# A change to a kernel

A Trainium2 kernel in Tile for eight cores. Each change is traced through the code before it is run; then its result is given, and at the end why.

## The inputs

From the reference program:

~~~python
kernel_name = 'mk_sandwich_d1_jaxref_r8_21e0ab'
~~~

The reference program's inputs, by name, type and shape, before any split over the cores:

~~~text
L0_attn_x: bfloat16 [4, 1024, 128]
L0_attn_Wq: bfloat16 [128, 128]
L0_attn_bq: bfloat16 [128]
L0_attn_Wk: bfloat16 [128, 128]
L0_attn_bk: bfloat16 [128]
L0_attn_Wv: bfloat16 [128, 128]
L0_attn_bv: bfloat16 [128]
L0_attn_Wo: bfloat16 [128, 128]
L0_attn_bo: bfloat16 [128]
L0_ffn_Wq: bfloat16 [128, 128]
L0_ffn_bq: bfloat16 [128]
L0_ffn_Wk: bfloat16 [128, 128]
L0_ffn_bk: bfloat16 [128]
L0_ffn_Wv: bfloat16 [128, 128]
L0_ffn_bv: bfloat16 [128]
L0_ffn_Wo: bfloat16 [128, 128]
L0_ffn_bo: bfloat16 [128]
L0_ffn_ln1_g: bfloat16 [128]
L0_ffn_ln1_b: bfloat16 [128]
L0_ffn_ln2_g: bfloat16 [128]
L0_ffn_ln2_b: bfloat16 [128]
L0_ffn_gate_w: bfloat16 [128, 8]
L0_ffn_gate_b: bfloat16 [8]
L0_ffn_W1: bfloat16 [8, 128, 512]
L0_ffn_b1: bfloat16 [8, 512]
L0_ffn_W2: bfloat16 [8, 512, 128]
L0_ffn_b2: bfloat16 [8, 128]
~~~

## The kernel

This version passes the check below. Parts that the changes do not touch are left out, as marked.

~~~python
import contextlib
import math
import ml_dtypes
import numpy as np
import concourse.bass as bass
from concourse import mybir
F32 = mybir.dt.float32
BF16 = mybir.dt.bfloat16
ALU = mybir.AluOpType
ACTF = mybir.ActivationFunctionType
ET = mybir.EngineType
I32 = mybir.dt.int32
GROUPS = [list(range(8))]
NB = 2
T = 1024
NQ = 256
KT = 8
H = 16
DH = 8
NE = 8
EPS = 1e-5
NEG = -1.0e30
SAFE = 75.0
EXCH = 4.0
SCALE = 1.0 / math.sqrt(DH)
def input_shard_spec():
    return {"L0_attn_x": ("core_a", None, None)}
def _tables():
    bf = ml_dtypes.bfloat16
    perm = np.zeros((4, 128, 160), np.float32)
    pos = np.ones((4, 4, T), np.float32)
    for r in range(4):
        own = [i for i in range(128) if i % 4 == r]
        order = own + [i for i in range(128) if i % 4 != r]
        for j, i in enumerate(order):
            perm[r, i, j] = 1.0
            for u in range(32):
                perm[r, j, 128 + u] = 0.0 if i <= 4 * u + r else NEG
        for kt in range(KT):
            for j, i in enumerate(order):
                p = 128 * kt + i
                pos[r, 0, kt * 128 + j] = -(p // 64) * 64
                pos[r, 1, kt * 128 + j] = -(p % 64)
    pk = np.zeros((4, 128, 2, T), np.float32)
    for h in range(8):
        for i in range(3):
            for w in range(2):
                pk[:, 16 * h + 8 + 2 * i + w, :, :] = pos[:, w, None, :]
        pk[:, 16 * h + 14, :, :] = 1.0
    aug = np.zeros((3, 256), np.float32)
# ... lines 51 to 81 left out
def kernel(tc, ins, outs):
# ... lines 83 to 85 left out
    A = lambda n: ins["L0_attn_" + n]
# ... lines 87 to 94 left out
    AX = mybir.AxisListType.X
    with contextlib.ExitStack() as es:
        cp = es.enter_context(tc.sbuf_pool(name="const", bufs=1))
        wp = es.enter_context(tc.sbuf_pool(name="work", bufs=2))
        sm = es.enter_context(tc.sbuf_pool(name="small", bufs=4))
        pp = es.enter_context(tc.sbuf_pool(name="probs", bufs=5))
        ps = es.enter_context(tc.psum_pool(name="ps", bufs=3))
# ... lines 102 to 104 left out
        done = {("v", "a", 0, 3)}
        class Chain:
            def __init__(self, gen=None, keys=(), eager=0):
                self.gen, self.keys, self.ct, self.eager = gen, set(keys), 0.0, eager
        class Clk:
            now = 0.0
            dve = 0.0
            pe = 0.0
            cur = Chain()
            forced = False
        ck = Clk()
        side = []
        def spend(c, dve=False):
            ch = ck.cur
            t = max(ch.ct, ck.now)
            if dve:
                t = max(t, ck.dve)
                ck.dve = t + c
            ch.ct = t + c
        def run(ch):
            prev, ck.cur = ck.cur, ch
            try:
                next(ch.gen)
            except StopIteration:
                side.remove(ch)
            ck.cur = prev
        def step_side():
            for ch in list(side):
                while ch in side and (ch.eager > 0 or ch.ct <= ck.now + 0.35):
                    ch.eager -= 1
                    run(ch)
        def drain_to(key):
            for _ in range(200):
                if key in done:
                    return
                ch = next(c for c in side if key in c.keys)
                ck.forced = True
                run(ch)
                ck.forced = False
                if ck.cur.gen is None:
                    ck.now = max(ck.now, ch.ct)
        class Timed:
            def __init__(self, eng, cost, dve):
                self.eng, self.cost, self.dve = eng, cost, dve
            def __getattr__(self, name):
                fn = getattr(self.eng, name)
                if name in ("partition_id", "snap"):
                    return fn
                def call(*a, **k):
                    ap = k.get("in_", None) if "reduce" in name else k.get("out", None)
                    if ap is None:
                        ap = a[1] if "reduce" in name else a[0]
                    spend(self.cost(name, ap), self.dve)
                    return fn(*a, **k)
                return call
        def vcost(name, ap):
            if name == "bn_stats":
                return 0.21
            if name == "bn_aggr":
                return 0.08
            n = ap.free_size()
            return (66 + (n / 2 if n > 1024 or (n == 1024 and name == "tensor_tensor") else n)) / 960 + 0.03
        def gcost(name, ap):
            return 0.75 + 0.16 * ap.free_size() if ap.free_size() <= 16 else 0.5 + ap.free_size() * 0.002
        V_, GT = Timed(nc.vector, vcost, True), Timed(nc.gpsimd, gcost, False)
        G_, P_, A_ = nc.gpsimd, nc.tensor, nc.scalar
        def pe(c):
            ck.pe = max(ck.pe, ck.now) + c
            spend(c + 0.3)
        def S(name="s"):
            return ps.tile([128, 1024], F32, tag="s", name=name)
        def M(name="m"):
            return pm.tile([128, 512], F32, tag="m", name=name)
        def Mb(name="mb"):
            return pm.tile([128, 1024], BF16, tag="m", name=name)
        def newacc():
            return pa.tile([128, 512], F32, tag="acc", name="acc")
        def accv(t):
            return t[:, 0:288].rearrange("p (q h c) -> p q h c", q=2, h=H)
        xt = [cp.tile([128, KT, 128], BF16, name=f"xt{b}") for b in range(NB)]
        def load_x(eng, b, hh):
            eng.dma_start(out=xt[b][:, 4 * hh : 4 * hh + 4, :],
                          in_=x[b, 512 * hh : 512 * hh + 512, :].rearrange("(k p) d -> p k d", p=128))
        warm = cp.tile([128, 8], F32, name="warm")
        zt = cp.tile([128, 512], BF16, name="zt")
        posr = cp.tile([128, T], BF16, name="posr")
        augK = cp.tile([128, 2, 8, 16], BF16, name="augK")
        augQ = cp.tile([128, 2, 8, 16], BF16, name="augQ")
        V_.memset(warm[:], 1.0)
        brow = {l: cp.tile([1, 2, 8, 16], BF16, name="brow" + l) for l in "af"}
        V_.memset(zt[:], 0.0)
        V_.memset(brow["a"][:], 0.0)
        V_.memset(augK[:], 0.0)
        V_.memset(augQ[:], 0.0)
        V_.memset(posr[:], 0.0)
        V_.memset(brow["f"][:], 0.0)
        A_.activation(out=warm[:, 0:1], in_=warm[:, 1:2], func=ACTF.Sqrt)
        hot = newacc()
        def heat(n):
            for _ in range(n):
                P_.matmul(hot[:, 256:512], lhsT=zt[:, 0:128], rhs=zt[:, 0:256], start=True, stop=True, skip_group_check=True)
        load_x(nc.sync, 0, 0)
        pid_s = nc.sync.partition_id()
        r_s = nc.sync.snap(pid_s % 4)
        perm = cp.tile([128, 160], BF16, name="perm")
        nc.sync.dma_start(out=perm[:], in_=perm_d[bass.ds(r_s, 1), :, :].rearrange("a p f -> (a p) f"))
        nc.sync.dma_start(out=posr[0:4, :], in_=pos_d[bass.ds(r_s, 1), :, :].rearrange("a p f -> (a p) f"))
        load_x(nc.sync, 0, 1)
        wr = {l + n: cp.tile([128, 128], BF16, name=l + n) for l in "af" for n in ("Wq", "Wk", "Wv", "Wo")}
        cb = cp.tile([128, 768], BF16, name="cb")
        cf = cp.tile([128, 20], F32, name="cf")
        A_.dma_start(out=wr["aWk"][:], in_=A("Wk")[:, :])
        A_.dma_start(out=wr["aWq"][:], in_=A("Wq")[:, :])
        A_.dma_start(out=cf[:], in_=cf_d[:, :])
        A_.dma_start(out=cb[:], in_=cb_d[:, :])
        G_.dma_start(out=brow["a"][:, :, :, 0:8], in_=A("bk")[:].rearrange("(o g h d) -> o g h d", o=1, g=2, h=8))
        G_.dma_start(out=augK[0:3, :, :, :].rearrange("p g h s -> p (g h s)"), in_=aug_d[:, :])
        G_.dma_start(out=augK[3:4, :, :, 0:8], in_=A("bk")[:].rearrange("(o g h d) -> o g h d", o=1, g=2, h=8))
        G_.dma_start(out=augQ[3:4, :, :, 0:8], in_=A("bq")[:].rearrange("(o g h d) -> o g h d", o=1, g=2, h=8))
        G_.dma_start(out=wr["aWv"][:], in_=A("Wv")[:, :])
        pid_v = V_.partition_id()
        g4_v = V_.snap((pid_v // 4) * 4)
        load_x(nc.sync, 1, 0)
        load_x(nc.sync, 1, 1)
        PK = cp.tile([128, 2, T], BF16, name="PK")
        nc.sync.dma_start(out=PK[:], in_=pk_d[bass.ds(r_s, 1), :, :, :].rearrange("a p g t -> (a p) g t"))
        nc.sync.dma_start(out=wr["aWo"][:], in_=A("Wo")[:, :])
        rows = cp.tile([8, 128], BF16, name="rows")
# ... lines 233 to 236 left out
        def load_bc(n, v):
            t = cp.tile([128, 128], BF16, name="bc" + n)
            nc.sync.dma_start(out=t[:], in_=v[:].unsqueeze(0).to_broadcast((128, 128)))
            bcs[n] = t
        nc.sync.dma_start(out=brow["f"][:, :, :, 0:8], in_=Fi("bk")[:].rearrange("(o g h d) -> o g h d", o=1, g=2, h=8))
        load_bc("abo", A("bo"))
        xo = [cp.tile([128, 2, 128], BF16, name=f"xo{b}") for b in range(NB)]
# ... lines 244 to 251 left out
            load_bc(n, v)
        gb = cp.tile([128, NE], BF16, name="gb")
        nc.sync.dma_start(out=gb[:], in_=Fi("gate_b")[:].unsqueeze(0).to_broadcast((128, NE)))
        gw = cp.tile([128, NE], BF16, name="gw")
        nc.sync.dma_start(out=gw[:], in_=Fi("gate_w")[:, :])
        b2 = cp.tile([NE, 128], BF16, name="b2")
        nc.sync.dma_start(out=b2[:], in_=Fi("b2")[:, :])
        b1r = cp.tile([32, 128], BF16, name="b1r")
        nc.sync.dma_start(out=b1r[:], in_=Fi("b1")[:, :].rearrange("e (f p) -> (e f) p", p=128))
        w1 = cp.tile([128, NE, 512], BF16, name="w1")
        nc.sync.dma_start(out=w1[:], in_=Fi("W1")[:, :, :].rearrange("e d f -> d e f"))
        w2 = cp.tile([128, NE, 4, 128], BF16, name="w2")
        nc.sync.dma_start(out=w2[:], in_=Fi("W2")[:, :, :].rearrange("e (f p) d -> p e f d", p=128))
        ident = cb[:, 0:128]
        negm = perm[:, 128:160]
        wpad = {l + n: cp.tile([128, 2, 8, 16], BF16, name=f"{l}{n}p") for l in "af" for n in ("Wq", "Wk")}
        maskf = cp.tile([128, 8, 128], BF16, name="maskf")
        Qms = [cp.tile([128, 2, 8, NQ], BF16, name=f"Qm{b}") for b in range(NB)]
        mhalf = cp.tile([128, 8], F32, name="mhalf")
        ebase = cp.tile([128, 16], F32, name="ebase")
        Mexp = cp.tile([128, 2, 8, 16], BF16, name="Mexp")
        V = [[cp.tile([128, KT, H, 9], BF16, name=f"V{l}{b}") for b in range(NB)] for l in range(2)]
        Pd = {k: cp.tile([128, H, 128], BF16, name=f"Pd{k}") for k in (1, 2, 3)}
        for n in ("aWk", "aWq"):
            V_.memset(wpad[n][:], 0.0)
        G_.memset(mhalf[:], -0.5)
        G_.memset(ebase[:], math.e)
        quart = cp.tile([128, 2], F32, name="quart")
        G_.memset(quart[:], 0.25)
        ones = cp.tile([128, 1], BF16, name="ones")
        G_.memset(ones[:], 1.0)
        G_.tensor_copy(maskf[:], cf[:, 3:11].unsqueeze(2).to_broadcast((128, 8, 128)))
        G_.memset(V[0][0][:, :, :, 8:9], 1.0)
        def pad_w(n):
            V_.tensor_copy(wpad[n][:, :, :, 0:8], wr[n][:].rearrange("p (g h d) -> p g h d", g=2, h=8))
        def stats(src, n):
            st = sm.tile([128, 8, 6], F32, tag="st", name="st")
            mv = sm.tile([128, 8, 2], F32, tag="mv", name="mv")
            for i in range(n):
                V_.bn_stats(out=st[:, i, :], in_=src(i))
            for i in range(n):
                V_.bn_aggr(out=mv[:, i, :], in_=st[:, i, :])
            return mv
        def rstd(mv, n, act=False):
            ve = sm.tile([128, 8], F32, tag="ve", name="ve")
            V_.tensor_scalar(out=ve[:, 0:n], in0=mv[:, 0:n, 1], scalar1=EPS, scalar2=None, op0=ALU.add)
            rs = sm.tile([128, 8], F32, tag="rs", name="rs")
            if act:
                sd = sm.tile([128, 8], F32, tag="sd", name="sd")
                A_.activation(out=sd[:, 0:n], in_=ve[:, 0:n], func=ACTF.Sqrt)
                V_.reciprocal(rs[:, 0:n], sd[:, 0:n])
            else:
                GT.tensor_tensor(out=rs[:, 0:n], in0=ve[:, 0:n], in1=mhalf[:, 0:n], op=ALU.pow)
            return rs
        def norm(dst, src, mv, rs, i, eng=None):
            (eng or V_).tensor_scalar(out=dst, in0=src, scalar1=mv[:, i, 0:1], scalar2=rs[:, i : i + 1], op0=ALU.subtract, op1=ALU.mult)
        def bc2(t):
            return t[:].unsqueeze(1).to_broadcast((128, 2, 128))
        def flat(t):
            return t[:].rearrange("p g h s -> p (g h s)")
        class St:
            pass
        def new_state(l, b):
            s = St()
            s.l, s.b = l, b
            s.Kp = wp.tile([128, 2, T], BF16, tag="Kp", name="Kp")
            s.qp = wp.tile([128, 2, NQ], BF16, tag="qp", name="qp")
            s.Qm = Qms[b]
            s.V = V["af".index(l)][b]
            return s
        def mm_k(s, dst, g, kT, c0, n, stop_aug=False):
            P_.matmul(dst, lhsT=flat(wpad[s.l + "Wk"])[:, 128 * g : 128 * g + 128], rhs=kT[:, c0 : c0 + n],
                      start=True, stop=s.l == "f", skip_group_check=True)
            if s.l == "a":
                P_.matmul(dst, lhsT=flat(augK)[:, 128 * g : 128 * g + 128], rhs=posr[:, c0 : c0 + n], start=False, stop=True,
                          skip_group_check=True)
        def ev_k(s, eng, src, g, c0, n):
            o = s.Kp[:, g, c0 : c0 + n]
            if s.l == "f":
                V_.tensor_scalar(out=o, in0=src, scalar1=kbf[:, g : g + 1], scalar2=None, op0=ALU.add)
            elif eng is A_:
                A_.activation(out=o, in_=src, func=ACTF.Copy)
            else:
                eng.tensor_copy(o, src)
        def mm_q(s, dst, g, qT, c0, n, first):
            P_.matmul(dst, lhsT=flat(wpad[s.l + "Wq"])[:, 128 * g : 128 * g + 128], rhs=qT, start=first, stop=s.l == "f",
                      skip_group_check=True)
            if s.l == "a":
                P_.matmul(dst, lhsT=flat(augQ)[:, 128 * g : 128 * g + 128], rhs=posr[:, 0:n], start=False, stop=True,
                          skip_group_check=True)
        def ev_q(s, src, g, c0, n):
            b = cf[:, g : g + 1] if s.l == "a" else qbf[:, g : g + 1]
            V_.tensor_scalar(out=s.qp[:, g, c0 : c0 + n], in0=src, scalar1=SCALE, scalar2=b, op0=ALU.mult, op1=ALU.add)
        def mask_q(s, g, c0, n):
            for c in range(c0, c0 + n, 128):
                V_.tensor_tensor(out=s.Qm[:, g, :, c : c + 128], in0=s.qp[:, g, c : c + 128].unsqueeze(1).to_broadcast((128, 8, 128)),
                                 in1=maskf[:], op=ALU.mult)
        def scatter_q(s):
            for h in range(8):
                nc.sync.dma_start(out=s.Qm[16 * h : 16 * h + 16, :, h, :], in_=s.qp[16 * h : 16 * h + 16, :, :])
        def mm_v(s, dst, kT, kts):
            for i, kt in enumerate(kts):
                P_.matmul(dst[:, 128 * i : 128 * i + 128], lhsT=kT[:, 128 * kt : 128 * kt + 128], rhs=wr[s.l + "Wv"][:],
                          start=(i % 4 == 0), stop=True, skip_group_check=True)
        def ev_v(s, src, kts):
            n = len(kts)
            V_.tensor_copy(s.V[:, kts[0] : kts[0] + n, :, 0:8], src[:, 0 : 128 * n].rearrange("p (k h d) -> p k h d", k=n, h=H))
        kbm = {}
        def kbound(l):
            wk, br = flat(wpad[l + "Wk"]), brow[l][:].rearrange("p g h s -> p (g h s)")
            V_.tensor_scalar(out=br, in0=br, scalar1=1.0 / math.sqrt(128.0), scalar2=None, op0=ALU.mult)
            yield
            gp = S("gram") if l == "a" else M("gram")
            for g in range(2):
                c = slice(128 * g, 128 * g + 128)
                P_.matmul(gp[:, c], lhsT=wk[:, c], rhs=wk[:, c], start=g == 0, stop=False, skip_group_check=True)
                P_.matmul(gp[:, c], lhsT=br[:, c], rhs=br[:, c], start=False, stop=True, skip_group_check=True)
            pe(0.3)
            gm = wp.tile([128, 2, 128], BF16, tag="gm", name="gm")
            V_.tensor_tensor(out=gm[:], in0=gp[:, 0:256].rearrange("p (g c) -> p g c", g=2),
                             in1=cb[:, 640:768].unsqueeze(1).to_broadcast((128, 2, 128)), op=ALU.mult)
            yield
            hp = gp if l == "a" else M("gram2")
            for g in range(2):
                P_.matmul(hp[:, 128 * g : 128 * g + 128], lhsT=gm[:, g, :], rhs=gm[:, g, :], start=g == 0, stop=True,
                          skip_group_check=True)
            pe(0.15)
            r = sm.tile([128, 2], F32, tag="r", name="r")
            hs = wp.tile([128, 2, 128], F32, tag="hs", name="hs")
            if l == "a":
                for g in range(2):
                    A_.activation(out=hs[:, g, :], in_=hp[:, 128 * g : 128 * g + 128], func=ACTF.Square, accum_out=r[:, g : g + 1])
            else:
                hc = wp.tile([128, 2, 128], F32, tag="hc", name="hc")
                V_.tensor_copy(hc[:], hp[:, 0:256].rearrange("p (g c) -> p g c", g=2))
                V_.tensor_tensor(out=hs[:], in0=hc[:], in1=hc[:], op=ALU.mult)
                V_.reduce_sum(r[:], hs[:], axis=AX)
            rb = sm.tile([128, 2], BF16, tag="rb", name="rb")
            V_.tensor_scalar(out=rb[:], in0=r[:], scalar1=1.0e30, scalar2=None, op0=ALU.min)
            yield
            tp = hp if l == "a" else M("trace")
            P_.matmul(tp[:, 0:2], lhsT=cb[:, 640:768], rhs=rb[:], start=True, stop=True)
            pe(0.05)
            tr = sm.tile([128, 2], F32, tag="tr", name="tr")
            V_.tensor_copy(tr[:], tp[:, 0:2])
            pw = sm.tile([128, 2], F32, tag="pw", name="pw")
            GT.tensor_tensor(out=pw[:], in0=tr[:], in1=quart[:], op=ALU.pow)
            kbm[l] = cp.tile([128, 2, 8], BF16, name="kbm" + l)
            yield
            for g in range(2):
                V_.tensor_scalar(out=kbm[l][:, g, :], in0=cf[:, 11:19], scalar1=pw[:, g : g + 1], scalar2=256.0 * 1.1,
                                 op0=ALU.mult, op1=ALU.mult)
            done.add(("kb", l))
        def flag(s, c0, nq, first=None, second=None):
            drain_to(("kb", s.l))
            sq = wp.tile([128, 2, NQ], BF16, tag="sq", name="sq")
# ... lines 408 to 419 left out
            bm = sm.tile([128, 1], F32, tag="bm", name="bm")
            V_.reduce_max(bm[:], bp[:, 0 : 8 * n], axis=AX)
            bf = sm.tile([128, 1], BF16, tag="bf", name="bf")
# ... lines 423 to 430 left out
            s.fl = sm.tile([1, 1], I32, tag="fl", name="fl")
            V_.tensor_scalar(out=s.fl[:], in0=cp_[0:1, 0:1], scalar1=0.5, scalar2=None, op0=ALU.is_gt)
            spend(0.1)
        spec = [None]
        def branch(s, qts, nk, key, masks=False):
            yield
            ahead = spec[0](key) if spec[0] and ck.forced and not masks else []
            rv = nc.values_load(s.fl[0:1, 0:1], engines=(ET.PE, ET.DVE),
                                skip_runtime_bounds_check_because="the flag is the result of a comparison")
            cur, ck.cur = ck.cur, Chain()
            keep = ck.dve
            with tc.If(rv > 0, preferred_fallthrough_block=False):
# ... lines 443 to 452 left out
            ck.cur, ck.dve = cur, keep
            spend(0.6)
            if masks:
                for g in range(2):
                    mask_q(s, g, 0, NQ)
            done.add(key)
        def true_max(s, qt, nk):
            qs = slice(128 * qt, 128 * qt + 128)
            mx = sm.tile([128, 2, H], F32, tag="mx", name="mx")
            neg = None
            if s.l == "a":
                neg = wp.tile([128, T], F32, tag="neg", name="neg")
                pq = M("pq")
                po = wp.tile([128, 4, 32], BF16, tag="po", name="po")
# ... lines 467 to 469 left out
                pqs = sm.tile([128, 1], F32, tag="pqs", name="pqs")
                V_.tensor_copy(pqs[:], pq[:, 0:1])
                for c in range(nk // 512):
                    pk = M("pk")
                    P_.matmul(pk[:], lhsT=cb[:, 512:640], rhs=posr[:, 512 * c : 512 * c + 512], start=True, stop=True)
                    V_.tensor_scalar(out=neg[:, 512 * c : 512 * c + 512], in0=pk[:], scalar1=pqs[:, 0:1], scalar2=NEG,
                                     op0=ALU.is_gt, op1=ALU.mult)
            for h in range(H):
                for c in range(nk // 512):
# ... lines 479 to 482 left out
                    if s.l == "a":
                        sb = wp.tile([128, 512], F32, tag="scs", name="scs")
# ... lines 485 to 489 left out
            V_.tensor_scalar(out=Mexp[:, :, :, 14], in0=mx[:, 0, :].rearrange("p (g h) -> p g h", g=2), scalar1=-1.0,
                             scalar2=None, op0=ALU.mult)
            for g in range(2):
                mt = M("mt")
                P_.matmul(mt[:, 0:128], lhsT=flat(Mexp)[:, 128 * g : 128 * g + 128], rhs=ident, start=True, stop=True)
                V_.tensor_tensor(out=s.qp[:, g, qs], in0=s.qp[:, g, qs], in1=mt[:, 0:128], op=ALU.add)
        def transp_x(xn, tp):
            for i in range(4):
                P_.transpose(tp[:, 128 * i : 128 * i + 128], xn[:, i, :], perm[:, 0:128])
        def drain(gen):
            for _ in gen:
                pass
        def own(xT, hh, n):
            return xT[:].rearrange("p (k c) -> p k c", c=128)[:, 4 * hh : 4 * hh + n, 0:32]
        def act(eng_cost, **k):
            A_.activation(**k)
            ck.now += eng_cost
        st = {}
        s0 = st["a", 0] = new_state("a", 0)
        for n in ("aWk", "aWq"):
            pad_w(n)
        xT0 = wp.tile([128, T], BF16, tag="xT", name="xT")
        xn0 = [wp.tile([128, 4, 128], BF16, tag="xn", name="xn") for _ in range(2)]
        heat(16)
        kb = kbound("a")
        next(kb)
        mv0 = stats(lambda i: xt[0][:, i, :], 4)
        ve0 = sm.tile([128, 8], F32, tag="ve", name="ve")
        V_.tensor_scalar(out=ve0[:, 0:4], in0=mv0[:, 0:4, 1], scalar1=EPS, scalar2=None, op0=ALU.add)
        sd0 = sm.tile([128, 8], F32, tag="sd", name="sd")
        A_.activation(out=sd0[:, 0:4], in_=ve0[:, 0:4], func=ACTF.Sqrt)
        next(kb)
        heat(6)
        rs0 = sm.tile([128, 8], F32, tag="rs", name="rs")
        V_.reciprocal(rs0[:, 0:4], sd0[:, 0:4])
        A_.activation(out=warm[:, 2:3], in_=warm[:, 1:2], func=ACTF.Exp)
        for i in range(4):
            norm(xn0[0][:, i, :], xt[0][:, i, :], mv0, rs0, i)
        next(kb)
        mv1 = stats(lambda i: xt[0][:, 4 + i, :], 4)
        tp0 = Mb("tp")
        transp_x(xn0[0], tp0)
        A_.activation(out=xT0[:, 0:512], in_=tp0[:, 0:512], func=ACTF.Copy)
        next(kb)
        rs1 = rstd(mv1, 4)
        heat(4)
        qps = hot
        for g in range(2):
            mm_q(s0, qps[:, 128 * g : 128 * g + 128], g, own(xT0, 0, 4), 0, 128, g == 0)
# ... lines 539 to 541 left out
        for g in range(2):
            A_.activation(out=s0.qp[:, g, 0:128], in_=qps[:, 128 * g : 128 * g + 128], func=ACTF.Identity,
                          bias=cf[:, g : g + 1], scale=SCALE)
        for g in range(2):
            ev_k(s0, A_, kps[g][:, 0:512], g, 0, 512)
        for h in range(8):
            A_.activation(out=s0.Qm[:, 1, h, 0:128], in_=s0.qp[:, 1, 0:128], func=ACTF.Copy, scale=cf[:, 3 + h : 4 + h])
        vps = S("vps")
        mm_v(s0, vps, xT0, range(0, 4))
        drain(kb)
        heat(4)
        fl0 = flag(s0, 0, 128, lambda: mask_q(s0, 0, 0, 128))
        next(fl0)
        next(fl0)
        heat(4)
        drain(fl0)
        for i in range(4):
            norm(xn0[1][:, i, :], xt[0][:, 4 + i, :], mv1, rs1, i)
        for k in (1, 2, 3):
            G_.memset(Pd[k][:, :, 0 : 32 * k], 0.0)
        G_.memset(V[0][1][:, :, :, 8:9], 1.0)
        G_.memset(Mexp[:], 0.0)
        def prep1_second():
            s, xT = s0, xT0
# ... lines 566 to 579 left out
            def keys():
                box.kps = S("kps")
                for g in range(2):
                    mm_k(s, box.kps[:, 512 * g : 512 * g + 512], g, xT[:], 512, 512)
            def first():
                mask_q(s, 0, 128, 128)
                x_stats(1, 0)
                keys()
            yield from flag(s, 128, 128, first, lambda: mask_q(s, 1, 128, 128))
            for g in range(2):
                act(0.48, out=s.Kp[:, g, 512:1024], in_=box.kps[:, 512 * g : 512 * g + 512], func=ACTF.Copy)
            yield from branch(s, [1], T, ("a", 0, 1))
            x_stats(1, 1)
            yield from v_side(s, xT, range(4, 8))
        ms = {}
        def x_stats(b, hh):
            mv = stats(lambda i: xt[b][:, 4 * hh + i, :], 4)
            ms[b, hh] = (mv, rstd(mv, 4))
        def k_group(s, kT, g):
            kps = S("kps")
# ... lines 600 to 602 left out
            def evac():
                if s.l == "a":
                    V_.scalar_tensor_tensor(out=s.Kp[:, g, :], in0=kps[:], scalar=kba[:, g : g + 1], in1=PK[:, g, :],
                                            op0=ALU.add, op1=ALU.add)
                elif ck.forced and g == 1:
                    act(1.1, out=s.Kp[:, g, :], in_=kps[:], func=ACTF.Identity, bias=kbf[:, 1:2])
                else:
                    ev_k(s, V_, kps[:], g, 0, 1024)
            return evac
        def k_side(s, kT):
            for g in range(2):
                yield
                ev = k_group(s, kT, g)
                pe(0.5)
                ev()
                if g == 0:
                    ck.cur.ct -= 1.1
        def q_mm(s, qT):
            qps = M("qps")
            for g in range(2):
                mm_q(s, qps[:, NQ * g : NQ * g + NQ], g, qT, 0, NQ, g == 0)
            return qps
        def q_ev(s, qps):
            for g in (0, 1):
                ev_q(s, qps[:, NQ * g : NQ * g + NQ], g, 0, NQ)
        def q_side(s, qT):
            yield
            drain_to("constsf")
            qps = q_mm(s, qT)
            pe(0.3)
            q_ev(s, qps)
            scatter_q(s)
            yield from flag(s, 0, NQ)
# ... lines 636 to 658 left out
        def v_side(s, kT, kts):
            n = len(kts)
            yield
            vps = S("vps")
            mm_v(s, vps, kT, kts)
            pe(0.5)
            ev_v(s, vps, kts)
            done.add(("v", s.l, s.b, kts[-1]))
        def prep1(b):
            s = st["a", b] = new_state("a", b)
            xT = wp.tile([128, T], BF16, tag="xT", name="xT")
            xns = []
            yield
            for hh in range(2):
                xn = wp.tile([128, 4, 128], BF16, tag="xn", name="xn")
# ... lines 674 to 685 left out
        qbf = cp.tile([128, 2], F32, name="qbf")
        kba = cp.tile([128, 2], F32, name="kba")
        kbf = cp.tile([128, 2], F32, name="kbf")
        b1c = cp.tile([128, 32], F32, name="b1c")
        cols = cp.tile([128, 8], BF16, name="cols")
        bo_bc = {}
        def bo_const(l, v):
            bvb = cp.tile([128, 128], BF16, name="bvb" + l)
            V_.tensor_copy(bvb[:], cols[:, v : v + 1].to_broadcast((128, 128)))
            yield
            bps = M("bps")
            P_.matmul(bps[:, 0:128], lhsT=bvb[:], rhs=wr[l + "Wo"][:], start=True, stop=True)
            pe(0.1)
            t = cp.tile([128, 128], F32, name="bo_bc" + l)
            V_.tensor_tensor(out=t[:], in0=bps[:, 0:128], in1=bcs[l + "bo"][:], op=ALU.add)
            bo_bc[l] = t
            done.add("bo" + l)
# ... lines 703 to 715 left out
        def consts_f():
# ... lines 717 to 727 left out
            bpv = bp[:, 0:16].rearrange("p (g v) -> p g v", g=2)
            V_.tensor_scalar(out=qbf[:], in0=bpv[:, :, 1], scalar1=SCALE, scalar2=None, op0=ALU.mult)
            V_.tensor_scalar(out=kbf[:], in0=bpv[:, :, 2], scalar1=cf[:, 2:3], scalar2=None, op0=ALU.add)
            done.add("constsf")
            yield from kbound("f")
            yield from bo_const("f", 3)
            yield
            tb = Mb("tb2")
# ... lines 736 to 739 left out
        x1 = [cp.tile([128, 2, 128], F32, name=f"x1{b}") for b in range(NB)]
        y0 = [cp.tile([128, 2, 128], F32, name=f"y0{b}") for b in range(NB)]
        y0T = [cp.tile([128, NQ], BF16, name=f"y0T{b}") for b in range(NB)]
        yall = [cp.tile([128, 8, NQ], BF16, name=f"yall{b}") for b in range(NB)]
        ysel = [cp.tile([128, 4, NQ], BF16, name=f"ysel{b}") for b in range(NB)]
        accs = {}
        heads = {}
        def post_head(key):
            acc = accs[key]
            rden = sm.tile([128, 2, H], F32, tag="rden", name="rden")
            V_.reciprocal(rden[:], acc[:, :, :, 8])
            O = heads[key] = wp.tile([128, 2, H, 8], BF16, tag="O", name="O")
            V_.tensor_tensor(out=O[:], in0=acc[:, :, :, 0:8], in1=rden[:].unsqueeze(3).to_broadcast((128, 2, H, 8)), op=ALU.mult)
        def post(l, b, dst):
            O = heads[l, b]
            yield
            tp = Mb("tp")
            for q in range(2):
                P_.transpose(tp[:, 128 * q : 128 * q + 128], O[:, q, :, :].rearrange("p h d -> p (h d)"), ident)
            pe(0.15)
            OT = wp.tile([128, 256], BF16, tag="OT", name="OT")
            V_.tensor_copy(OT[:], tp[:, 0:256])
            yield
            aps = M("aps")
            for q in range(2):
                P_.matmul(aps[:, 128 * q : 128 * q + 128], lhsT=OT[:, 128 * q : 128 * q + 128], rhs=wr[l + "Wo"][:],
                          start=(q == 0), stop=True, skip_group_check=True)
            pe(0.15)
            drain_to("bo" + l)
            V_.tensor_tensor(out=dst[:], in0=aps[:, 0:256].rearrange("p (q d) -> p q d", q=2), in1=bc2(bo_bc[l]), op=ALU.add)
        def to_T(yb, dst):
            yield
            tp = Mb("tp")
            for q in range(2):
                P_.transpose(tp[:, 128 * q : 128 * q + 128], yb[:, q, :], ident)
            pe(0.15)
            V_.tensor_copy(dst, tp[:, 0:256])
        def mid(b):
            a = wp.tile([128, 2, 128], F32, tag="a", name="a")
            yield from post("a", b, a)
            mv = stats(lambda i: a[:, i, :], 2)
            rs = rstd(mv, 2)
            for q in range(2):
                V_.tensor_scalar(out=a[:, q, :], in0=a[:, q, :], scalar1=mv[:, q, 0:1], scalar2=None, op0=ALU.subtract)
            for q in range(2):
                V_.scalar_tensor_tensor(out=x1[b][:, q, :], in0=a[:, q, :], scalar=rs[:, q : q + 1], in1=xo[b][:, q, :],
                                        op0=ALU.mult, op1=ALU.add)
            mv = stats(lambda i: x1[b][:, i, :], 2)
            rs = rstd(mv, 2)
            yb = wp.tile([128, 2, 128], BF16, tag="yb", name="yb")
            for q in range(2):
                norm(yb[:, q, :], x1[b][:, q, :], mv, rs, q)
            yield from to_T(yb, y0T[b][:])
            t0 = ck.cur.ct
            with tc.collective(replica_groups=GROUPS, shared_outs=[yall[b][:]], sems=1) as cc:
                cc.remote_dma_broadcast_einops(yall[b][:], y0T[b][:], remote_sem=cc.sems[0], repeat="R p f -> S p R f")
                cc.wait_inc(cc.sems[0], 16, acquire=[yall[b][:]])
            s = st["f", b] = new_state("f", b)
            yield from q_side(s, y0T[b][:])
            for q in range(2):
                norm(y0[b][:, q, :], x1[b][:, q, :], mv, rs, q)
            G_.tensor_tensor(out=y0[b][:], in0=y0[b][:], in1=bc2(bcs["l1b"]), op=ALU.add)
            ck.cur.ct = max(ck.cur.ct, t0 + EXCH)
            yield
            V_.tensor_copy(ysel[b][:], yall[b][:, bass.ds(g4_v, 4), :])
            kT = ysel[b][:].rearrange("p r t -> p (r t)")
            yield from k_side(s, kT)
            yield from branch(s, [0, 1], T, ("f", b))
            yield from v_side(s, kT, range(0, 8))
        h_ = [cp.tile([128, 2, 128], F32, name=f"h{b}") for b in range(NB)]
        hT = cp.tile([128, 2 * NQ], BF16, name="hT")
        cw = [cp.tile([128, 2, NE], F32, name=f"cw{b}") for b in range(NB)]
        zacc = [cp.tile([128, 2, 128], F32, name=f"z{b}") for b in range(NB)]
        def mid2(b):
            a = wp.tile([128, 2, 128], F32, tag="a", name="a2")
            yield from post("f", b, a)
            mv = stats(lambda i: a[:, i, :], 2)
            rs = rstd(mv, 2)
            for q in range(2):
                V_.scalar_tensor_tensor(out=a[:, q, :], in0=a[:, q, :], scalar=mv[:, q, 0:1], in1=bcs["l1g"][:],
                                        op0=ALU.subtract, op1=ALU.mult)
            hb = wp.tile([128, 2, 128], BF16, tag="yb", name="hb")
            for q in range(2):
                V_.scalar_tensor_tensor(out=hb[:, q, :], in0=a[:, q, :], scalar=rs[:, q : q + 1], in1=y0[b][:, q, :],
                                        op0=ALU.mult, op1=ALU.add)
            yield from to_T(hb, hT[:, NQ * b : NQ * b + NQ])
            done.add(("h", b == 1))
            for q in range(2):
                V_.scalar_tensor_tensor(out=h_[b][:, q, :], in0=a[:, q, :], scalar=rs[:, q : q + 1], in1=y0[b][:, q, :],
                                        op0=ALU.mult, op1=ALU.add)
            yield
            gp = M("gp")
            for q in range(2):
                P_.matmul(gp[:, 8 * q : 8 * q + 8], lhsT=hT[:, NQ * b + 128 * q : NQ * b + 128 * q + 128], rhs=gw[:],
                          start=(q == 0), stop=True, skip_group_check=True)
            pe(0.1)
            done.add(("gp", b))
            lg = sm.tile([128, 2, NE], F32, tag="lg", name="lg")
            V_.tensor_tensor(out=lg[:], in0=gp[:, 0:16].rearrange("p (q e) -> p q e", q=2),
                             in1=gb[:].unsqueeze(1).to_broadcast((128, 2, NE)), op=ALU.add)
            top = sm.tile([128, 2, 8], F32, tag="top", name="top")
            ex = sm.tile([128, 2, NE], F32, tag="ex", name="ex")
            for q in range(2):
                V_.max(top[:, q, :], lg[:, q, :])
            V_.tensor_tensor(out=ex[:], in0=lg[:], in1=top[:, :, 0:1].to_broadcast((128, 2, NE)), op=ALU.subtract)
            ee = sm.tile([128, 2, NE], F32, tag="ee", name="ee")
            GT.tensor_tensor(out=ee[:].rearrange("p q e -> p (q e)"), in0=ebase[:], in1=ex[:].rearrange("p q e -> p (q e)"),
                             op=ALU.pow)
            sel = sm.tile([128, 2, NE], F32, tag="sel", name="sel")
            V_.tensor_tensor(out=sel[:], in0=lg[:], in1=top[:, :, 1:2].to_broadcast((128, 2, NE)), op=ALU.is_ge)
            den = sm.tile([128, 2], F32, tag="den", name="den")
            V_.reduce_sum(den[:], ee[:], axis=AX)
            V_.reciprocal(den[:], den[:])
            V_.tensor_tensor(out=sel[:], in0=sel[:], in1=ee[:], op=ALU.mult)
            V_.tensor_tensor(out=cw[b][:], in0=sel[:], in1=den[:].unsqueeze(2).to_broadcast((128, 2, NE)), op=ALU.mult)
            cwb = sm.tile([128, 2, NE], BF16, tag="cwb", name="cwb")
            V_.tensor_copy(cwb[:], cw[b][:])
            done.add(("cw", b))
            yield
            while held[0]:
                ck.cur.ct = ck.now + 0.5
                yield
            ctp = Mb("ctp")
            for q in range(2):
                P_.transpose(ctp[0:8, 128 * q : 128 * q + 128], cwb[:, q, :], ident)
            pe(0.15)
            cT = sm.tile([8, 256], BF16, tag="cT", name="cT")
            V_.tensor_copy(cT[:], ctp[0:8, 0:256])
            yield
            while held[0]:
                ck.cur.ct = ck.now + 0.5
                yield
            zp = M("zp")
            for q in range(2):
                P_.matmul(zp[:, 128 * q : 128 * q + 128], lhsT=cT[:, 128 * q : 128 * q + 128], rhs=b2[:],
                          start=(q == 0), stop=True, skip_group_check=True)
            pe(0.15)
            zpv = zp[:, 0:256].rearrange("p (q d) -> p q d", q=2)
            if ("z", 2 * b) in done:
                V_.tensor_tensor(out=zacc[b][:], in0=zacc[b][:], in1=zpv, op=ALU.add)
            else:
                V_.tensor_copy(zacc[b][:], zpv)
                done.update([("z", 2 * b), ("z", 2 * b + 1)])
            G_.tensor_tensor(out=h_[b][:], in0=h_[b][:], in1=bc2(bcs["l2b"]), op=ALU.add)
            done.add(("zb", b))
        fin = [cp.tile([128, 2, 128], BF16, name=f"fin{b}") for b in range(NB)]
        def final(b, q0, q1):
            last = (b, q1) == (1, 2)
            n = q1 - q0
            qs = range(q0, q1)
            fall = cp.tile([128, n, 8, 128], BF16, name=f"fall{b}{q0}")
            a = wp.tile([128, 2, 128], F32, tag="a", name="za")
            drain_to(("zb", b))
            mv = stats(lambda i: zacc[b][:, q0 + i, :], n)
            rs = rstd(mv, n, last)
            yield
            for q in qs:
                V_.scalar_tensor_tensor(out=a[:, q, :], in0=zacc[b][:, q, :], scalar=mv[:, q - q0, 0:1], in1=bcs["l2g"][:],
                                        op0=ALU.subtract, op1=ALU.mult)
            for q in qs:
                V_.scalar_tensor_tensor(out=a[:, q, :], in0=a[:, q, :], scalar=rs[:, q - q0 : q - q0 + 1], in1=h_[b][:, q, :],
                                        op0=ALU.mult, op1=ALU.add)
            mv = stats(lambda i: a[:, q0 + i, :], n)
            rs = rstd(mv, n, last)
            for q in qs:
                V_.tensor_scalar(out=a[:, q, :], in0=a[:, q, :], scalar1=mv[:, q - q0, 0:1], scalar2=None, op0=ALU.subtract)
            yield
            for q in qs:
                V_.scalar_tensor_tensor(out=fin[b][:, q, :], in0=a[:, q, :], scalar=rs[:, q - q0 : q - q0 + 1], in1=x1[b][:, q, :],
                                        op0=ALU.mult, op1=ALU.add)
            with tc.collective(replica_groups=GROUPS, shared_outs=[fall[:]], sems=1) as cc:
                cc.remote_dma_broadcast_einops(fall[:], fin[b][:, q0:q1, :], remote_sem=cc.sems[0], repeat="R p q f -> S p q R f")
                cc.wait_inc(cc.sems[0], 16, acquire=[fall[:]])
            ov = out.rearrange("(g b) (q p r) d -> b g q p r d", b=2, q=2, r=4)
            for g in range(2):
                for q in qs:
                    (nc.scalar if last and g == 1 else nc.sync).dma_start(out=ov[b, g, q], in_=fall[:, q - q0, 4 * g : 4 * g + 4, :])
            yield
        def pv(s, acc, Pap, kt, q, h, first):
            P_.matmul(acc[:, q, h, :], lhsT=Pap, rhs=s.V[:, kt, h, :], start=first, stop=True, skip_group_check=True)
        def get_acc(key):
            if key not in accs:
                accs[key] = accv(newacc())
                return True
            return False
        def units1(b):
            key = ("a", b)
            for q in range(2):
                for kt in range(4 * q + 4):
                    k = max(0, kt - 4 * q)
                    lo = 32 * k
                    hs = 8 if k <= 1 else 16
                    for h0 in range(0, H, hs):
                        yield unit1(key, q, kt, k, lo, hs, h0, kt >= 4 * q)
        def unit1(key, q, kt, k, lo, hs, h0, diag):
            u = St()
            w = 128 if k <= 1 else 128 - lo
            c0 = lo if hs == 8 else 0
            m = 128 - lo
            def qk(redo=False):
# ... lines 940 to 955 left out
            def exp():
                u.P = pp.tile([128, 8, 128], BF16, tag="P", name="P")[:] if k == 0 else Pd[k][:, h0 : h0 + hs, :]
                A_.activation(out=u.P[:, :, lo:128], in_=u.sv[:, :, c0 : c0 + m], func=ACTF.Exp)
            def dopv():
                drain_to(("v", "a", key[1], 7 if key[1] == 1 or kt >= 4 else 3))
                first = get_acc(key)
                for i in range(hs):
                    pv(st[key], accs[key], u.P[:, i, :], kt, q, h0 + i, first and i == 0)
# ... lines 964 to 968 left out
        def units2(b):
            for kt in range(KT):
                for h0 in range(0, H, 4):
                    yield unit2(("f", b), kt, h0)
        def unit2(key, kt, h0):
            u = St()
            def qk(redo=False):
                s = st[key]
                if not redo:
                    u.s = S()
                u.sv = u.s[:].rearrange("p (h c) -> p h c", c=NQ)
                for i in range(4):
                    h = h0 + i
                    P_.matmul(u.sv[:, i, :], lhsT=s.Kp[:, h // 8, 128 * kt : 128 * kt + 128], rhs=s.Qm[:, h // 8, h % 8, :],
                              start=(i % 2 == 0), stop=True, skip_group_check=True)
            def exp():
                u.P = pp.tile([128, 4, NQ], BF16, tag="P", name="P2")
                A_.activation(out=u.P[:], in_=u.sv, func=ACTF.Exp)
            def dopv():
                drain_to(("v", "f", key[1], 7))
                first = get_acc(key)
                for i in range(4):
                    for q in range(2):
                        pv(st[key], accs[key], u.P[:, i, 128 * q : 128 * q + 128], kt, q, h0 + i, first and i == 0 and q == 0)
# ... lines 993 to 998 left out
        def units_moe(e, t0, n, need):
            nf = 1024 // n
            box = St()
            nf = min(nf, 4)
            for f0 in range(0, 4, nf):
                yield unit_moe(e, t0, n, f0, nf, box, need)
        def unit_moe(e, t0, n, f0, nf, box, need):
            u = St()
            nt = n // 128
            def qk(redo=False):
                u.s = S()
                u.sv = u.s[:, 0 : nf * n].rearrange("p (f c) -> p f c", c=n)
                for i in range(nf):
                    f = f0 + i
                    P_.matmul(u.sv[:, i, :], lhsT=w1[:, e, 128 * f : 128 * f + 128], rhs=hT[:, t0 : t0 + n],
                              start=(i * n % 512 == 0), stop=True, skip_group_check=True)
            def exp():
                drain_to("b1c")
                u.g1 = pp.tile([128, nf, n], BF16, tag="P", name="g1")
                for i in range(nf):
                    f = f0 + i
                    A_.activation(out=u.g1[:, i, :], in_=u.sv[:, i, :], func=ACTF.Gelu, bias=b1c[:, 4 * e + f : 4 * e + f + 1])
# ... lines 1021 to 1050 left out
        def add(us):
            units.extend(us)
            return len(units) - 1
# ... lines 1054 to 1067 left out
        def after(i):
            if i == e0:
                post_head(("a", 0))
                return [Chain(mid(0), [("f", 0), ("v", "f", 0, 7)])]
            if i == e1:
                post_head(("a", 1))
                return [Chain(mid(1), [("f", 1), ("v", "f", 1, 7)])]
            if i == e2:
                post_head(("f", 0))
                return [Chain(mid2(0), [("h", False), ("cw", 0), ("zb", 0)])]
            if i == e3:
                post_head(("f", 1))
                return [Chain(mid2(1), [("h", True), ("cw", 1), ("zb", 1)], 3)]
            if i == e4:
                return [Chain(final(0, 0, 2))]
            if i == e5:
                return [Chain(final(1, 0, 1))]
            return []
        done.add(("a", 0))
        LOOK = 2
        n = len(units)
        pos = [0, 0]
        def ahead(key):
            us = []
            while pos[0] - pos[1] < 3 and pos[0] < n and units[pos[0]].need == key and len(us) < ahead_max:
                us.append(units[pos[0]])
                units[pos[0]].qk()
                pos[0] += 1
            return us
        spec[0] = ahead
        ck.forced = True
        ahead_max = 1
        drain(branch(s0, [0], 512, ("a", 0)))
        ck.forced = False
        ahead_max = 2
        V_.tensor_copy(s0.V[:, 0:4, :, 0:8], vps[:, 0:512].rearrange("p (k h d) -> p k h d", k=4, h=H))
        ck.now = ck.dve = 0.0
        side.append(Chain(prep1_second(), [("a", 0, 1), ("v", "a", 0, 7)]))
        late = [(("a", 0, 1), lambda: [Chain(consts_a(), ["boa"]), Chain(prep1(1), [("a", 1), ("v", "a", 1, 7)])]),
                (("a", 1), lambda: [Chain(consts_f(), ["constsf", ("kb", "f"), "bof", "b1c"])])]
        def do_exp():
            u = units[pos[1]]
            u.exp()
            ck.pe = max(ck.pe, ck.now) + u.pw
            ck.now = max(ck.now + u.w, ck.pe)
            pos[1] += 1
        def need(key):
            if key not in done:
                while pos[1] < pos[0]:
                    do_exp()
                drain_to(key)
        for i in range(-LOOK, n + 1):
            while pos[0] < n and pos[0] <= i + LOOK:
                need(units[pos[0]].need)
                if pos[0] <= i + LOOK:
                    units[pos[0]].qk()
                    pos[0] += 1
            if 0 <= i < n and pos[1] <= i:
                do_exp()
            if 0 <= i - 1 < n:
                units[i - 1].pv()
                for ch in after(i - 1):
                    ch.ct = ck.dve
                    side.insert(0, ch)
            if 0 <= i < n:
                while late and late[0][0] in done:
                    for ch in late.pop(0)[1]():
                        ch.ct = ck.now
                        side.append(ch)
                step_side()
        A_.activation(out=warm[:, 4:5], in_=warm[:, 1:2], func=ACTF.Sqrt)
        for ch in list(side):
            while ch in side:
                run(ch)
        drain(final(1, 1, 2))
~~~

## The check

Each version is built for the chip and then run in the instruction-level simulator with its race detector on. The run must end, and the outputs must be finite and agree with the reference within bounds. A version can fail by a data race, a semaphore race, a deadlock, NaN or inf, wrong values, a read of memory that it has not written, or a refusal by the build. The simulator fills memory that was never written with NaN and refuses most reads of bytes that still belong to an earlier tile. Tile gives a tile its slot at its first write; tiles of one tag take their slots in the order in which the code first writes them, while other ready work may be reordered; a deadlock over slots is found when the kernel is built. The race detector takes semaphore waits and drains, with what follows from them, as order. Queue order serves between TensorE's matmuls and transposes, except in the row-tile case below; on another engine it does not order a compute instruction's write after an earlier compute instruction's read, whatever the distance. It also counts as data races, when nothing orders them, two engines on one PSUM bank and 32-partition quadrant, reads included; two matmuls from different row tiles of one tiling mode into one bank and quadrant; and two Pool instructions in which different Q7 cores both read or both write the same 16 partitions, the cores being counted from each operand's start partition. A wait on an engine's compute instruction covers its earlier compute instructions. Most reads of SBUF or PSUM bytes last written under another tensor's name are refused, padding included.

## Change 1, to the kernel above

~~~diff
--- before.py
+++ after.py
@@ -21,7 +21,7 @@
 EPS = 1e-5
 NEG = -1.0e30
 SAFE = 75.0
-EXCH = 4.0
+EXCH = 3.2
 SCALE = 1.0 / math.sqrt(DH)
 def input_shard_spec():
     return {"L0_attn_x": ("core_a", None, None)}
@@ -191,6 +191,8 @@
         augK = cp.tile([128, 2, 8, 16], BF16, name="augK")
         augQ = cp.tile([128, 2, 8, 16], BF16, name="augQ")
         V_.memset(warm[:], 1.0)
+        epst = cp.tile([128, 1], F32, name="epst")
+        V_.memset(epst[:], EPS)
         brow = {l: cp.tile([1, 2, 8, 16], BF16, name="brow" + l) for l in "af"}
         V_.memset(zt[:], 0.0)
         V_.memset(brow["a"][:], 0.0)
@@ -267,14 +269,12 @@
         wpad = {l + n: cp.tile([128, 2, 8, 16], BF16, name=f"{l}{n}p") for l in "af" for n in ("Wq", "Wk")}
         maskf = cp.tile([128, 8, 128], BF16, name="maskf")
         Qms = [cp.tile([128, 2, 8, NQ], BF16, name=f"Qm{b}") for b in range(NB)]
-        mhalf = cp.tile([128, 8], F32, name="mhalf")
         ebase = cp.tile([128, 16], F32, name="ebase")
         Mexp = cp.tile([128, 2, 8, 16], BF16, name="Mexp")
         V = [[cp.tile([128, KT, H, 9], BF16, name=f"V{l}{b}") for b in range(NB)] for l in range(2)]
         Pd = {k: cp.tile([128, H, 128], BF16, name=f"Pd{k}") for k in (1, 2, 3)}
         for n in ("aWk", "aWq"):
             V_.memset(wpad[n][:], 0.0)
-        G_.memset(mhalf[:], -0.5)
         G_.memset(ebase[:], math.e)
         quart = cp.tile([128, 2], F32, name="quart")
         G_.memset(quart[:], 0.25)
@@ -293,15 +293,14 @@
                 V_.bn_aggr(out=mv[:, i, :], in_=st[:, i, :])
             return mv
         def rstd(mv, n, act=False):
-            ve = sm.tile([128, 8], F32, tag="ve", name="ve")
-            V_.tensor_scalar(out=ve[:, 0:n], in0=mv[:, 0:n, 1], scalar1=EPS, scalar2=None, op0=ALU.add)
             rs = sm.tile([128, 8], F32, tag="rs", name="rs")
             if act:
                 sd = sm.tile([128, 8], F32, tag="sd", name="sd")
-                A_.activation(out=sd[:, 0:n], in_=ve[:, 0:n], func=ACTF.Sqrt)
+                A_.activation(out=sd[:, 0:n], in_=mv[:, 0:n, 1], func=ACTF.Sqrt, bias=epst[:, 0:1])
+                spend(0.3)
                 V_.reciprocal(rs[:, 0:n], sd[:, 0:n])
             else:
-                GT.tensor_tensor(out=rs[:, 0:n], in0=ve[:, 0:n], in1=mhalf[:, 0:n], op=ALU.pow)
+                GT.tensor_scalar(out=rs[:, 0:n], in0=mv[:, 0:n, 1], scalar1=EPS, scalar2=-0.5, op0=ALU.add, op1=ALU.pow)
             return rs
         def norm(dst, src, mv, rs, i, eng=None):
             (eng or V_).tensor_scalar(out=dst, in0=src, scalar1=mv[:, i, 0:1], scalar2=rs[:, i : i + 1], op0=ALU.subtract, op1=ALU.mult)
@@ -514,10 +513,8 @@
         kb = kbound("a")
         next(kb)
         mv0 = stats(lambda i: xt[0][:, i, :], 4)
-        ve0 = sm.tile([128, 8], F32, tag="ve", name="ve")
-        V_.tensor_scalar(out=ve0[:, 0:4], in0=mv0[:, 0:4, 1], scalar1=EPS, scalar2=None, op0=ALU.add)
         sd0 = sm.tile([128, 8], F32, tag="sd", name="sd")
-        A_.activation(out=sd0[:, 0:4], in_=ve0[:, 0:4], func=ACTF.Sqrt)
+        A_.activation(out=sd0[:, 0:4], in_=mv0[:, 0:4, 1], func=ACTF.Sqrt, bias=epst[:, 0:1])
         next(kb)
         heat(6)
         rs0 = sm.tile([128, 8], F32, tag="rs", name="rs")
@@ -810,6 +807,11 @@
         hT = cp.tile([128, 2 * NQ], BF16, name="hT")
         cw = [cp.tile([128, 2, NE], F32, name=f"cw{b}") for b in range(NB)]
         zacc = [cp.tile([128, 2, 128], F32, name=f"z{b}") for b in range(NB)]
+        def resid(b, a, rs):
+            for q in range(2):
+                V_.scalar_tensor_tensor(out=h_[b][:, q, :], in0=a[:, q, :], scalar=rs[:, q : q + 1], in1=y0[b][:, q, :],
+                                        op0=ALU.mult, op1=ALU.add)
+            yield
         def mid2(b):
             a = wp.tile([128, 2, 128], F32, tag="a", name="a2")
             yield from post("f", b, a)
@@ -824,10 +826,8 @@
                                         op0=ALU.mult, op1=ALU.add)
             yield from to_T(hb, hT[:, NQ * b : NQ * b + NQ])
             done.add(("h", b == 1))
-            for q in range(2):
-                V_.scalar_tensor_tensor(out=h_[b][:, q, :], in0=a[:, q, :], scalar=rs[:, q : q + 1], in1=y0[b][:, q, :],
-                                        op0=ALU.mult, op1=ALU.add)
-            yield
+            if b == 0:
+                yield from resid(b, a, rs)
             gp = M("gp")
             for q in range(2):
                 P_.matmul(gp[:, 8 * q : 8 * q + 8], lhsT=hT[:, NQ * b + 128 * q : NQ * b + 128 * q + 128], rhs=gw[:],
@@ -843,8 +843,16 @@
                 V_.max(top[:, q, :], lg[:, q, :])
             V_.tensor_tensor(out=ex[:], in0=lg[:], in1=top[:, :, 0:1].to_broadcast((128, 2, NE)), op=ALU.subtract)
             ee = sm.tile([128, 2, NE], F32, tag="ee", name="ee")
-            GT.tensor_tensor(out=ee[:].rearrange("p q e -> p (q e)"), in0=ebase[:], in1=ex[:].rearrange("p q e -> p (q e)"),
-                             op=ALU.pow)
+            if b == 0:
+                GT.tensor_tensor(out=ee[:].rearrange("p q e -> p (q e)"), in0=ebase[:], in1=ex[:].rearrange("p q e -> p (q e)"),
+                                 op=ALU.pow)
+            else:
+                th = sm.tile([128, 2, NE], F32, tag="th", name="th")
+                A_.activation(out=th[:], in_=ex[:], func=ACTF.Tanh, scale=0.5)
+                spend(0.3)
+                V_.tensor_scalar(out=ex[:], in0=th[:], scalar1=-1.0, scalar2=1.0, op0=ALU.mult, op1=ALU.add)
+                V_.reciprocal(ex[:], ex[:])
+                V_.scalar_tensor_tensor(out=ee[:], in0=th[:], scalar=1.0, in1=ex[:], op0=ALU.add, op1=ALU.mult)
             sel = sm.tile([128, 2, NE], F32, tag="sel", name="sel")
             V_.tensor_tensor(out=sel[:], in0=lg[:], in1=top[:, :, 1:2].to_broadcast((128, 2, NE)), op=ALU.is_ge)
             den = sm.tile([128, 2], F32, tag="den", name="den")
@@ -855,6 +863,8 @@
             cwb = sm.tile([128, 2, NE], BF16, tag="cwb", name="cwb")
             V_.tensor_copy(cwb[:], cw[b][:])
             done.add(("cw", b))
+            if b == 1:
+                yield from resid(b, a, rs)
             yield
             while held[0]:
                 ck.cur.ct = ck.now + 0.5
@@ -1136,7 +1146,7 @@
                         side.append(ch)
                 step_side()
         A_.activation(out=warm[:, 4:5], in_=warm[:, 1:2], func=ACTF.Sqrt)
-        for ch in list(side):
-            while ch in side:
+        side.append(Chain(final(1, 1, 2)))
+        while side:
+            for ch in list(side):
                 run(ch)
-        drain(final(1, 1, 2))
~~~

### Trace

1. The diff, in order.
 - `EXCH` goes from 4.0 to 3.2; it only feeds `ck.cur.ct`.
 - New const tile `epst` [128,1] F32, set by a VectorE memset.
 - `mhalf` and its memset are removed.
 - `rstd` drops tag `ve`. Its ACT arm takes `mv[:, 0:n, 1]` with bias `epst`; its Pool arm becomes one `tensor_scalar` add then pow.
 - The prologue drops `ve0` and uses the same Sqrt with bias.
 - New generator `resid` writes `h_[b]`. For b=0 it stays where it was; for b=1 it moves after `done.add(("cw", b))`.
 - For b=1 `ee` is built from Tanh, with new tag `th`, and `ex` is overwritten.
 - The tail adds `final(1, 1, 2)` to `side` and runs the chains round-robin.

2. `EXCH`. Can a smaller number release data too early? Its one printed use is `ck.cur.ct = max(ck.cur.ct, t0 + EXCH)`, a Python clock that picks emission order. The arrival of `yall[b]` is guarded by `cc.wait_inc(cc.sems[0], 16, acquire=[yall[b][:]])`, which does not depend on it. The read `V_.tensor_copy(ysel[b][:], yall[b]...)` therefore still follows the acquire.

3. `epst`. Is it written before the first read? `V_.memset(epst[:], EPS)` fills all 128 partitions near the top, and the first reader is the prologue Sqrt on `mv0`. This is a DVE-to-ACT dependence on a named tile, so Tile supplies the wait. A [128,1] F32 bias pointer is an ordinary ACTIVATE operand; the Trainium skill's ScalarE page gives `func(scale * in + bias)`. With n=4, `mv0[:, 0:4, 1]` is [128,4] at a step of 2 elements, and `bn_aggr` writes both entries for i=0..3. `sd0[:, 0:4]` has the same shape, and the reciprocal reads just those columns.

4. `mhalf` and `ve`. Does a printed reader remain? `mhalf` appeared only in the old `rstd`, and `ve` only there and in the prologue. `ebase` and `quart` keep their memsets. The partly omitted `consts_a`, `consts_f` and others cannot be checked for a stray use, so the verdict does not rest on them.

5. Pool arm of `rstd`. The result is `(var + EPS) ** -0.5`, with immediates 1e-5 and -0.5 and op order add then pow: the old value. The operands are SBUF F32 from partition 0, so each Q7 core handles its own 16 partitions. The input comes from VectorE and is waited for. `GT` goes through `Timed`, where `out` is a keyword and `ap.free_size()` is 4, 2 or 1; `gcost` handles these. Pow on Pool already served `rs`, `pw` and `ee`; only the tensor-scalar form is new, and nothing printed excludes it. The variance is nonnegative, so the base is at least 1e-5 and no NaN follows.

6. ACT arm. It runs only when `last = (b, q1) == (1, 2)`, so n=1. `sd[:, 0:1]` is written and then inverted; both calls inside `final(1,1,2)` pass through it. `spend(0.3)` changes only the clock.

7. `resid` for b=1. Could `a` or `rs` be overwritten while held longer? `a` has tag `a` with two slots in `wp`. `mid2(1)` takes one; the next users are `final(0,0,2)` and then the `final(1,...)` tiles. `final(1,0,1)` first writes its `a` after `drain_to(("zb", 1))`, and `zb` is added after `resid`. So at most `final(0)` takes the other slot. `rs` has four slots; `final(0)` adds at most two before `resid`, giving at most three live. Even a fuller tag would not overwrite them: it waits for readers or the build deadlocks, since Tile's release depends on every accessor.

8. Order on `h_[1]`. `resid` writes it, then `G_.tensor_tensor(out=h_[b][:]...)` adds `l2b`, then `final` reads it after `zb`. Emission order keeps this sequence, as `yield from resid` sits before the `held` loops. The DVE write and Pool read-modify-write are tracked on the tile. `y0[1]` was completed in `mid(1)`. With the old `yield` gone for b=1, `to_T` runs straight into `gp`; the matmul reads `hT` after its copy, a tracked dependence.

9. Tanh form. With t = tanh(x/2), (1+t)/(1-t) = e^x. The code computes `th`, then `ex = 1 - th`, its reciprocal, and `(th + 1) * ex`. At x=0: t=0, ee=1. At x=-2: t=-0.7616, 0.2384/1.7616=0.1353. At x=-40: t=-1, 0/2=0. Since x≤0, the denominator stays in [1,2]. Cancellation near t=-1 leaves an absolute error around 1e-7, harmless beside a largest term of 1. Overwriting `ex` while ACT reads it is a WAR dependence, but the overwrite needs `th`, so it follows that read's completion. `sel` compares `lg`, so the selection is unaffected.

10. Tail loop. Does interleaving create a slot cycle? With [f(1,0,1), f(0,0,2), f(1,1,2)] in step, the third `a` write needs the first's slot, whose last read is in f(1,0,1)'s third stage, emitted later. That stage allocates no rotating tile. `fall` names differ (`fall00`, `fall10`, `fall11`), `fin[1]` is used in disjoint q halves, and each collective has its own semaphore.

11. The same loop walks a snapshot without the old `while ch in side` guard. Can a chain be removed meanwhile? `drain_to(("zb",1))` inside f(1,0,1) can finish `mid2(1)`; if that stood later in the snapshot, `run` would meet StopIteration again and `side.remove(ch)` would raise. This needs f(1,0,1) still unstarted and `mid2(1)` unfinished at loop end. `mid2(1)` starts at e3 with eager 3 and is stepped through the MoE units. e4, e5 and `held` lie in omitted lines, so this remains possible but unshown. f(1,1,2), appended last, finds earlier chains already run or finished, and `final` chains do not drain one another.

12. Weighing: the arithmetic is equivalent, the moved reads are tracked, and slots likely resolve. The riskiest new access is `resid(1)` reading `a` and `rs` late; it closes on `drain_to(("zb", b))` preceding the next `final(1,...)` tiles. The unguarded snapshot is the remaining risk and would surface as a build failure. The forecast is a pass.

Verdict before the run: it passes the check (chance of passing: 80 in 100).

### Result

The version was refused by the build.

~~~text
AssertionError: tensor_scalar on nc.gpsimd: op0=add and op1=pow must each be one of bypass, add, subtract, mult, max, min, is_equal, is_gt, is_ge, is_le, is_lt, the Pool engine's TENSOR_SCALAR op set (neuron-cc: NCC_IXCG966 "Instruction engine check failed (Pool)"; a bit-vector op pair is a Vector-engine-only form there, NCC_IBIR766). not_equal and the bit-vector ops run on nc.vector.tensor_scalar; divide, pow, mod and abs_max on neither engine's tensor_scalar
~~~

## Trying a fix

The message refuses a `tensor_scalar` on `nc.gpsimd` with `op0=add` and `op1=pow`: add is in the Pool set it lists, pow is not, and VectorE's `tensor_scalar` has no pow either. The change brought this about in the Pool arm of `rstd`, where `GT.tensor_scalar` adds `EPS` and raises to -0.5. `GT` wraps `nc.gpsimd`, and the first call, `rs1 = rstd(mv1, 4)`, already reaches that arm. Step 5 had cleared the form by pointing to Pool pow uses that were all `tensor_tensor`. A repair that keeps the pow on Pool has to supply the add apart from the pow, and an exponent tile. Moving the call to VectorE would be refused too, so that arm again gets `ve` and `mhalf`. Both Sqrt paths keep `epst`. No other printed `tensor_scalar` uses pow.

~~~diff
--- before.py
+++ after.py
@@ -270,4 +270,5 @@
         maskf = cp.tile([128, 8, 128], BF16, name="maskf")
         Qms = [cp.tile([128, 2, 8, NQ], BF16, name=f"Qm{b}") for b in range(NB)]
+        mhalf = cp.tile([128, 8], F32, name="mhalf")
         ebase = cp.tile([128, 16], F32, name="ebase")
         Mexp = cp.tile([128, 2, 8, 16], BF16, name="Mexp")
@@ -276,4 +277,5 @@
         for n in ("aWk", "aWq"):
             V_.memset(wpad[n][:], 0.0)
+        G_.memset(mhalf[:], -0.5)
         G_.memset(ebase[:], math.e)
         quart = cp.tile([128, 2], F32, name="quart")
@@ -301,5 +303,7 @@
                 V_.reciprocal(rs[:, 0:n], sd[:, 0:n])
             else:
-                GT.tensor_scalar(out=rs[:, 0:n], in0=mv[:, 0:n, 1], scalar1=EPS, scalar2=-0.5, op0=ALU.add, op1=ALU.pow)
+                ve = sm.tile([128, 8], F32, tag="ve", name="ve")
+                V_.tensor_scalar(out=ve[:, 0:n], in0=mv[:, 0:n, 1], scalar1=EPS, scalar2=None, op0=ALU.add)
+                GT.tensor_tensor(out=rs[:, 0:n], in0=ve[:, 0:n], in1=mhalf[:, 0:n], op=ALU.pow)
             return rs
         def norm(dst, src, mv, rs, i, eng=None):
~~~

VectorE adds `EPS` and Pool takes the power by `tensor_tensor`, the pair that passed before, so the refusal goes. `mhalf` and four `ve` slots return; beyond the passing kernel stand only `epst` and four `th` slots of 64 bytes per partition. What the early stop may have hidden is the round-robin tail with two `a` slots and its unguarded snapshot, and the emission order under `EXCH` 3.2. The slots recount without a cycle, so a pass is likely. Chance of passing: 82 in 100.

The patched version passed the check.

The pass confirms that the refused Pool instruction was the fault, and shows no second fault in the tail loop or under `EXCH` 3.2; the patched version was not run on a chip. The patch cures the fault. It gives up the fused add and pow, so `mhalf` and the VectorE add into `ve` return in the Pool arm. No run tested a hunk alone. The printed lines show no other place to mend.

## Why change 1 failed

What decides the case is the Pool engine's own op set for `tensor_scalar`, which the build message lists. It binds one instruction form, so an op that the same engine takes in `tensor_tensor` can still be illegal here.

Before the change these lines were protected by their split: VectorE did the add with `EPS`, and Pool took the power against a tile of exponents.

On a chip. The build refuses this version, so no program exists and nothing reaches a chip.

The trace in hindsight. Step 5 went wrong. It noted that "only the tensor-scalar form is new, and nothing printed excludes it", and closed the question on the absence of a rule.

The printed code gave a warning: the old `rstd` spent a VectorE add, a constant tile `mhalf` and a Pool instruction on one scalar power, and `pw` and `ee` likewise use the tiles `quart` and `ebase`. That pattern suggests a limit without stating the list of ops.

Step 12 ranked the unguarded loop of step 11 as the remaining risk; the patched version keeps that loop and passed. Step 10 says the third stage of `final` allocates no rotating tile, which holds, since `fall` comes from the const pool and the tiles `a`, `st`, `mv` and `rs` are taken earlier.

To carry over. When a change fuses two instructions, here a VectorE add and a Pool pow, into one Pool `tensor_scalar`, check each op against that instruction's own op set; pow accepted in a Pool `tensor_tensor` does not make it legal there.
